# A change to a kernel

A Trainium2 kernel in raw Bass. Each change is traced through the code before it is run; then its result is given, and at the end why.

## The inputs

From the reference program:

~~~python
kernel_name = 'mk_adaln_d1_jaxref_r8_998096'
_drawn_inputs = setup_inputs
def setup_inputs(seed: int=0):
    np.random.seed(seed)
    _w = jnp.asarray
    def _L0_attn_setup():
        import jax, jax.numpy as jnp
        import numpy as np
        D_MODEL = 128
        NUM_HEADS = 16
        D_K = D_MODEL // NUM_HEADS
        ROPE_THETA = 10000.0
        def _apply_rope(t):
            S, dk = (t.shape[-2], t.shape[-1])
            inv_freq = 1.0 / ROPE_THETA ** (jnp.arange(0, dk, 2) / dk)
            angles = jnp.outer(jnp.arange(S), inv_freq)
            cos = jnp.repeat(jnp.cos(angles), 2, axis=-1).astype(t.dtype)
            sin = jnp.repeat(jnp.sin(angles), 2, axis=-1).astype(t.dtype)
            t_even = t[..., 0::2]
            t_odd = t[..., 1::2]
            t_rot = jnp.stack([-t_odd, t_even], axis=-1).reshape(t.shape)
            return t * cos + t_rot * sin
        key = jax.random.key(seed)
        kx, kq, kk, kv, ko = jax.random.split(key, 5)
        B, S = (4, 256)
        std = (2.0 / (D_MODEL + D_MODEL)) ** 0.5
        def w(k):
            return jax.random.truncated_normal(k, -3.0, 3.0, (D_MODEL, D_MODEL), jnp.float32) * std
        return {'x': jax.random.normal(kx, (B, S, D_MODEL), jnp.float32), 'Wq': w(kq), 'Wk': w(kk), 'Wv': w(kv), 'Wo': w(ko)}
    _L0_attn_in = _L0_attn_setup()
    def _L0_ffn_setup():
        import jax, jax.numpy as jnp
        import numpy as np
        import math
        N_EXP = 8
        TOP_K = 2
        CAPACITY_FACTOR = 1.25
        def _capacity(num_tokens):
            cap = math.floor(TOP_K * CAPACITY_FACTOR * num_tokens / N_EXP)
            cap += cap % 2
            return int(cap)
        key = jax.random.key(seed)
        k1, k2, k3, k4 = jax.random.split(key, 4)
        B, C, d = (4, 128, 128)
        x = jax.random.normal(k1, (B, C, d), dtype=jnp.float32)
        w_g = jax.random.normal(k2, (d, N_EXP), dtype=jnp.float32) * 0.02
        c_fc = jax.random.normal(k3, (N_EXP, d, 4 * d), dtype=jnp.float32) * 0.02
        c_proj = jax.random.normal(k4, (N_EXP, 4 * d, d), dtype=jnp.float32) * 0.02
        return {'x': x, 'w_g': w_g, 'c_fc': c_fc, 'c_proj': c_proj}
    _L0_ffn_in = _L0_ffn_setup()
    _L0_c = _w((lambda *s: np.random.randn(*s).astype(np.float32) * 0.05)(1, 128))
    _L0_wmod = _w((lambda *s: np.random.randn(*s).astype(np.float32) * 0.05)(128, 6 * 128) * 128 ** (-0.5))
    _d = {'L0_attn_x': _L0_attn_in['x'], 'L0_attn_Wq': _L0_attn_in['Wq'], 'L0_attn_Wk': _L0_attn_in['Wk'], 'L0_attn_Wv': _L0_attn_in['Wv'], 'L0_attn_Wo': _L0_attn_in['Wo'], 'L0_ffn_w_g': _L0_ffn_in['w_g'], 'L0_ffn_c_fc': _L0_ffn_in['c_fc'], 'L0_ffn_c_proj': _L0_ffn_in['c_proj'], 'L0_c': _L0_c, 'L0_wmod': _L0_wmod}
    _x0 = _d['L0_attn_x']
    _d['L0_attn_x'] = jax.random.normal(jax.random.fold_in(jax.random.key(seed), 1), (1, 2048, 128), dtype=_x0.dtype)
    del _x0
    return _d
def setup_inputs(seed=0):
    import zlib
    import numpy as np
    out = dict(_drawn_inputs(seed))
    spreads = {}
    factors = {'L0_attn_Wq': 2.929,
     'L0_attn_Wk': 2.835,
     'L0_ffn_w_g': 6.83,
     'L0_ffn_c_fc': 6.067,
     'L0_ffn_c_proj': 5.962}
    for name, (base, spread) in spreads.items():
        noise = np.random.default_rng([zlib.crc32(name.encode()), seed]).standard_normal(out[name].shape)
        drawn = base * np.exp(spread * noise) if base else spread * noise
        out[name] = jnp.asarray(drawn.astype(out[name].dtype))
    for name, factor in factors.items():
        out[name] = (out[name] * factor).astype(out[name].dtype)
    return out
~~~

## The kernel

This version passes the check below. Parts that the changes do not touch are left out, as marked.

~~~python
import numpy as np
import concourse.bass as bass
from concourse import mybir
from contextlib import ExitStack
P = 128
S = 2048
D = 128
H = 16
DK = D // H
NT = S // P
QB = 512
NB = S // QB
TB = QB // P
GH = 4
NG = H // GH
NPAIR = H // 2
E = 8
TOPK = 2
F = 4 * D
NF = F // P
CAP = 2 * int(1.25 * S) // E
CT = CAP // P
NSLOT = E * CAP
ROW = D + 2
NOWHERE = 1e6
SCALE = float(DK) ** -0.5
EPS = 1e-5
TERMS = [(0, 1), (0, 2), (0, 0), (1, 0), (2, 0), (1, 1)]
ROWS = DK * len(TERMS)
KROWS = ROWS + 3
DW = 2
AW = 3
PR = 16
D_KIND = ("mod", "q", "k", "max", "norm", "wo", "logit", "rank")
A_KIND = ("xt", "v", "negmax", "ot", "h2t", "score")
QW = 256
NC = S // QW
UT = QW // P
NU = NC * NG
MB = 4
def units():
    return [(c, g) for c in range(NC) for g in range(NG)]
def max_pieces(u):
    c, _ = units()[u]
    pieces = []
    for i in range(UT * c, UT * (c + 1)):
        b = i // TB
        pieces += [((a,), i, k0, QB) for k0 in range(0, QB * b, QB) for a in range(GH // 2)]
        keys = P * (i + 1) - QB * b
        if 2 * keys <= QB:
            pieces.append(((0, 1), i, QB * b, keys))
        else:
            pieces += [((a,), i, QB * b, keys) for a in range(GH // 2)]
    return pieces
def on_diagonal(u, kp):
    return kp == units()[u][0]
def key_columns(u, kp):
    return [(0, 0, QW), (QW, P, QW)] if on_diagonal(u, kp) else [(0, 0, QW), (QW, 0, QW)]
def score_columns(u, kp):
    at, lo, hi = key_columns(u, kp)[1]
    return at + hi - lo
BATCHES = [(TB * b, TB) for b in range(NB - 1)] + [(TB * (NB - 1), UT), (TB * (NB - 1) + UT, UT)]
BATCH_AFTER = {2 * b + 1: b for b in range(NB - 1)} | {NC - 2: NB - 1, NC - 1: NB}
ROUTES = [(0, TB * (NB - 1))] + BATCHES[NB - 1:]
LN_TILES = [slice(0, TB), slice(TB, 2 * TB), slice(2 * TB, NT)]
MAXR = ROUTES[0][1]
def epilogue(b):
    steps = [("norm", b, t) for t in range(0, BATCHES[b][1], 2)] + [("ot", b), ("wo", b), ("h2", b), ("h2t", b)]
    return steps + (routing(b - NB + 2) if b >= NB - 2 else [])
def routing(r):
    return [("logit", r), ("rank", r)] + [("scatter", r, m) for m in range(TOPK * ROUTES[r][1])]
def projections(b):
    steps = [("xn", b), ("xt", b), ("q", b), ("k", b)]
    if b >= 2:
        steps += [("split", b, n) for n in range(12)]
    return steps + [("v", b)]
LAUNCH_AT = {2: 4, 3: 12}
class Planner:
    ROW, COL, FULL = "row", "col", "full"
    SWITCH, DRAIN, SEEN = 0.1, 0.165, 0.095
    EXTRA = {"xt": (0.44, 0.65), "q": (1.72, 1.2), "k": (1.72, 1.2), "v": (0.86, 0.5), "norm": (0.88, 1.0),
             "ot": (0.44, 0.5), "wo": (0.86, 2.7), "h2t": (0.44, 0.65), "logit": (1.0, 5.0), "rank": (0.6, 6.0),
             "negmax": (0.12, 0.3)}
    def __init__(self):
# ... lines 85 to 87 left out
        self.pe = self.dve = self.act = self.pool = 0.0
        self.mode = self.ROW
        self.d_free, self.a_free = [0.0] * DW, [0.0] * AW
        self.nd = self.na = 0
# ... lines 92 to 96 left out
    def switch(self, mode):
        return self.SWITCH if mode != self.mode else 0.0
    def issue(self, mode, at, busy):
        self.mode = mode
        self.pe = at + busy
        return self.pe + self.DRAIN + self.SEEN
    def d_start(self, mode, ready=0.0):
        return max(self.pe + self.switch(mode), self.d_free[self.nd % DW], ready)
    def a_start(self, banks, mode, ready=0.0):
        return max([self.pe + self.switch(mode), ready] + [self.a_free[(self.na + n) % AW] for n in range(banks)])
    def d_use(self, seen, pace, last):
        start = max(self.dve, seen)
        self.dve = start + pace
        self.d_free[self.nd % DW] = start + last + 0.06
        self.nd += 1
    def a_use(self, seen, pace, last):
        start = max(self.act, seen)
        self.act = start + pace
        self.a_free[self.na % AW] = start + last + 0.06
        self.na += 1
        return start + last
    def piece(self, u, n, at):
        pairs, i, k0, keys = max_pieces(u)[n]
        masked = k0 + keys == P * (i + 1)
        columns = len(pairs) * keys
        seen = self.issue(self.ROW, at, columns / 2400 + 0.004 * len(pairs) + 0.112 * masked * len(pairs))
        self.d_use(seen, 0.064 + columns / 480, 0.155 + columns / 480)
        self.plan.append(("max", u, n))
        if n == len(max_pieces(u)) - 1:
            self.plan.append(("maxend", u))
            self.dve += 0.3
            self.pool = max(self.pool, self.dve + 0.1) + 1.5
            self.chains.append([self.pool + 0.1, [("negmax", u)]])
    def scores(self, u, kt, a, at):
        wide = score_columns(u, kt)
        seen = self.issue(self.ROW, at, wide / 2400 + 0.008 + 0.224 * on_diagonal(u, kt))
        for half in range(2):
            self.exp_end.append(self.a_use(seen, 0.05 + wide / 1200, 0.17 + wide / 1200) + 0.06)
        self.plan.append(("score", u, kt, a))
    def av_time(self, part):
        u, kt, n = part
        _, lo, hi = key_columns(u, kt)[n]
        return (hi - lo) / 600 - 0.02
# ... lines 140 to 153 left out
    def chain_start(self, chain):
        step = chain[1][0]
        if step[0] == "logit" and any(s[0] == "scatter" and s[1] < step[1] for c in self.chains for s in c[1]):
            return float("inf")
        if step[0] in D_KIND:
            return self.d_start(self.FULL, chain[0])
        if step[0] in A_KIND:
            return self.a_start(1, self.FULL, chain[0])
        return max(self.pe, chain[0])
# ... lines 163 to 186 left out
        chain[0] = end
        if not chain[1]:
            self.chains.remove(chain)
    def run(self):
# ... lines 191 to 193 left out
        while pieces or scores:
# ... lines 195 to 197 left out
            never = float("inf")
            at_max = self.d_start(self.ROW) if pieces else never
            if pieces and pieces[0][1] == 0 and pieces[0][0] % (2 * NG) == 0 and pieces[0][0] >= 4 * NG:
                at_max = max(at_max, self.rows_in.get(pieces[0][0] // (2 * NG), never))
            at_score = never
            if scores:
                u, kt, a = scores[0]
                t = len(self.exp_end)
                if u in self.score_ready and (t < PR or len(self.av_end) > (t - PR + 1) // GH):
                    at_score = self.a_start(2, self.ROW, self.score_ready[u])
                    if t >= PR:
                        at_score = max(at_score, self.av_end[(t - PR + 1) // GH] - 0.4)
            chain = min(self.chains, key=lambda c: (self.chain_start(c), c[0])) if self.chains else None
            at_chain = self.chain_start(chain) if chain else never
            at_av, end_av = never, never
            done = len(self.av_end)
            if groups and len(self.exp_end) >= GH * (done + 1):
# ... lines 215 to 217 left out
                end_av = at_av + self.av_time(groups[0]) + self.SWITCH
            soon = min(at_max, at_score, at_chain, at_av)
            if soon == never:
                raise ValueError("nothing can go on")
            if not pieces and soon > self.pe + 2 * WARM:
                self.plan.append(("warm",))
                self.issue(self.ROW, self.pe + self.switch(self.ROW), WARM)
                continue
            near = soon + NEAR
            if at_chain <= near and at_chain - chain[0] > AGE:
                self.chain_step(chain, at_chain)
            elif self.mode == self.COL and at_av <= near and groups[0][2] and end_av <= min(at_score, at_max) + JOIN:
                self.avs(groups.pop(0), at_av)
            elif at_score <= near and self.act - at_score < CALM:
# ... lines 232 to 236 left out
            elif at_score <= near:
                self.scores(*scores.pop(0), at_score)
            elif at_chain <= near and (at_chain + 0.5 < min(at_score, at_max) + LATE or at_chain + 0.5 < min(at_score, at_max) or chain[1][0][0] == "negmax"):
                self.chain_step(chain, at_chain)
            elif at_av <= near and (end_av <= at_score + LATE and end_av <= at_max + LATE_D or min(at_score, at_max) == never):
                self.avs(groups.pop(0), at_av)
            elif min(at_max, at_score, at_chain) < never and min(at_max, at_score, at_chain) <= soon + HOLD:
                if at_score <= min(at_max, at_chain):
                    self.scores(*scores.pop(0), at_score)
                elif at_max <= at_chain:
# ... lines 247 to 259 left out
        while self.chains:
            chain = min(self.chains, key=self.chain_start)
            self.chain_step(chain, self.chain_start(chain))
        return self.plan
NEAR, CALM, LATE, LATE_D, HOLD, JOIN = 0.05, 1.0, 0.3, -0.2, 0.2, -1.0
FLIGHT, AGE = 4.2, 3.0
AHEAD = 4
FLIGHT_EARLY, EARLY = 6.0, 16
WARM, WARM_FIRST = 0.22, 9
LOADS_FROM, GATES_FROM, ZEROS_FROM = 16, 23, 8
GET_AFTER = (1, 2)
# ... lines 271 to 288 left out
def block_kernel(nc, x, Wq, Wk, Wv, Wo, w_g, c_fc, c_proj, c, wmod, cos_t, sin_t, pad_t, out):
    f32, bf16, u32 = mybir.dt.float32, mybir.dt.bfloat16, mybir.dt.uint32
    ALU, ACT, AX = mybir.AluOpType, mybir.ActivationFunctionType, mybir.AxisListType
    st = Steps()
    plan, dring, aring = st.plan, st.dring, st.aring
    q_rows = nc.dram_tensor("q_rows", (H, ROWS, S), bf16)
    k_rows = nc.dram_tensor("k_rows", (H, ROWS, S), bf16)
    slots_x = nc.dram_tensor("slots_x", (NSLOT, ROW), f32)
    parts_y = nc.dram_tensor("parts_y", (TOPK * S, D), f32)
    ctx = ExitStack()
    with ctx:
        def sb(name, shape, dt=f32):
            return ctx.enter_context(nc.sbuf_tensor(name, shape, dt))
        def sem(name):
            return ctx.enter_context(nc.semaphore(name))
        X = sb("X", [P, NT, D])
        XN = sb("XN", [P, NT, ROW])
        hT = sb("hT", [P, S])
        KS = sb("KS", [P, NPAIR, S], bf16)
        QP = sb("QP", [P, NPAIR, 2, QB], bf16)
        VX = sb("VX", [P, NT, H, DK + 1])
        PRB = sb("PRB", [P, PR, QB])
        part_set = sb("part_set", [P, 2, 2, 3, QB], bf16)
        CS = sb("CS", [P, 2, S])
        W1 = CS[:, :, :].rearrange("p a s -> p (a s)").rearrange("p (e f) -> p e f", e=E)
        W2 = sb("W2", [P, E, NF, D])
        OT = sb("OT", [P, NG, QB])
        RT = sb("RT", [P, 2, 3, QB])
        wsb = sb("wsb", [P, 6, D])
        wg = sb("wg", [P, E])
        wm = W2[:, 0:2, :, :].rearrange("p e f d -> p (e f d)")[:, 0:6 * D]
        MODB = sb("MODB", [P, 2, D])
        modT = sb("modT", [P, 4])
        ccol = sb("ccol", [P, 4])
        silu_b = sb("silu_b", [P, P])
        sign = sb("sign", [P, D])
        stats = sb("stats", [P, NT, 6])
        mv = sb("mv", [P, 2, NT, 2])
        veps = sb("veps", [P, NT])
        half = sb("half", [P, NT])
        rstd = sb("rstd", [P, 2, NT])
        shift = sb("shift", [P, 2, NT])
        ident = sb("ident", [P, P])
        mask_i = sb("mask_i", [P, 2, P], bf16)
        mask_c = sb("mask_c", [P, 2, P], bf16)
        identb = mask_i[:, 0, :]
        before = sb("before", [P, P])
        ones = sb("ones", [P, P])
        mpart = sb("mpart", [P, MB, GH * UT, NB])
        mx = sb("mx", [P, MB, GH * UT])
        nm = sb("nm", [P, MB, 3, GH * UT])
        nmp = sb("nmp", [P, MB, UT, 2, 3, GH // 2], bf16)
        mrow = sb("mrow", [3 * GH, MB, QW], bf16)
        rl = sb("rl", [P, 2, H])
        LG = sb("LG", [P, MAXR, E])
        T8 = sb("T8", [P, MAXR, 8])
        I8 = sb("I8", [P, MAXR, 8], u32)
        io = sb("io", [P, E])
        idx_s, rk_s, keep_s = (sb(n, [P, TOPK * MAXR]) for n in ("idx_s", "rk_s", "keep_s"))
        OH_s, incl_s, before_s, restart = (sb(n, [P, E * TOPK * MAXR]) for n in ("OH_s", "incl_s", "before_s", "restart"))
        count = sb("count", [P, E, TOPK])
        restart_half = sb("restart_half", [P, E * TOPK * TB // 2])
        first_s = sb("first_s", [P, E * MAXR])
        taken = sb("taken", [P, MAXR])
        slot_s = sb("slot_s", [P, 3, TOPK * MAXR])
        put_at = sb("put_at", [P, 2, TOPK * MAXR], u32)
        back_to = sb("back_to", [P, E, CT], u32)
        row_id = sb("row_id", [P, TOPK, NT])
        row_u = sb("row_u", [P, TOPK, NT], u32)
        wt = sb("wt", [P, 3, MAXR])
        empty = sb("empty", [P, CT, ROW])[:, :, :]
        XK = sb("XK", [P, MAXR, ROW])
        On = sb("On", [P, TB, D])
        XK_late = RT[:, 0, :, :].rearrange("p r q -> p (r q)")[:, 0:(NT - MAXR) * ROW].rearrange("p (t d) -> p t d", d=ROW)
        OnT = sb("OnT", [P, QB])
        flat = KS[:, :, :].rearrange("p a s -> p (a s)").bitcast(f32)
        XB = flat[:, 0:2 * CT * ROW].rearrange("p (n t d) -> p n t d", n=2, t=CT)
        XBT = flat[:, 3 * CAP:5 * CAP].rearrange("p (n s) -> p n s", n=2)
        YB = flat[:, 5 * CAP:7 * CAP].rearrange("p (n t d) -> p n t d", n=2, t=CT)
        flatq = QP[:, :, :, :].rearrange("p h a s -> p (h a s)").bitcast(f32)
        flatp = PRB[:, :, :].rearrange("p a b -> p (a b)")
        HG = [half[:, 0:NF * CAP].rearrange("p (f s) -> p f s", f=NF) for half in (flatq, flatp[:, TOPK * NT * D:])]
        GY = flatp[:, 0:TOPK * NT * D].rearrange("p (k t d) -> p k t d", k=TOPK, t=NT)
        WK = ctx.enter_context(nc.psum_tensor("work", [P, 2 * DW, QB], f32))
        SC = [ctx.enter_context(nc.psum_tensor(f"score{i}", [P, QB], f32)) for i in range(3)]
        AV = ctx.enter_context(nc.psum_tensor("av", [P, QB], f32))
        mask_in = sem("mask_in")
        w_in, mod_in, ones_in, w2_in, w1_in = (
            sem(n) for n in ("w_in", "mod_in", "ones_in", "w2_in", "w1_in"))
        x_in = [sem(f"x_in{b}") for b in range(NB)]
        rope_in = [sem(f"rope_in{b}") for b in range(NB)]
        wm_in, wqk_in = sem("wm_in"), sem("wqk_in")
        first_part, first_rest = sem("first_part"), sem("first_rest")
        wg_in, zero_out, parts_zero = sem("wg_in"), sem("zero_out"), sem("parts_zero")
        qk_put = [sem(f"qk_put{b}") for b in range(NB)]
        qk_got = [sem(f"qk_got{b}") for b in range(NB)]
        qk_more = [sem(f"qk_more{b}") for b in range(NB)]
        m_got = [sem(f"m_got{i}") for i in range(MB)]
        const_ok = sem("const_ok")
        pool_step = sem("pool_step")
        dve_step = sem("dve_step")
        dve_const = sem("dve_const")
        act_silu = sem("act_silu")
        silu_ok = sem("silu_ok")
        rot_ok = sem("rot_ok")
        stats_ok, rstd_ok, xn_ok = sem("stats_ok"), sem("rstd_ok"), sem("xn_ok")
        modt_ok, modb_ok = sem("modt_ok"), sem("modb_ok")
        d_full, d_free = [sem(f"d_full{i}") for i in range(DW)], [sem(f"d_free{i}") for i in range(DW)]
        a_full, a_read = [sem(f"a_full{i}") for i in range(AW)], sem("a_read")
        roped, parts_ok = sem("roped"), sem("parts_ok")
        mx_ok, nmp_ok, mrow_ok = sem("mx_ok"), sem("nmp_ok"), sem("mrow_ok")
# ... lines 400 to 414 left out
        def wait_full(eng, step):
            if step[0] in D_KIND:
                r = dring[step]
                eng.wait_ge(d_full[r % DW], 2 * (r // DW + 1))
                return WK[:, 2 * (r % DW):2 * (r % DW) + 2, :]
            r = aring[step]
            eng.wait_ge(a_full[r % AW], r // AW + 1)
            return SC[r % AW]
        def wait_read(eng, step):
            if step[0] in D_KIND:
                eng.wait_ge(d_free[dring[step] % DW], dring[step] // DW + 1)
            else:
                eng.wait_ge(a_read, st.areads[step])
        def wait_bank(eng, r):
            kind, count = st.bank_use[r]
            eng.wait_ge(exped if kind == "exp" else a_read, count)
        def slot_free(step):
            return d_free[dring[step] % DW]
        def xk_tiles(first, nt):
            if first < MAXR:
                return XK[:, first:first + nt, :]
            return XK_late[:, first - MAXR:first - MAXR + nt, :]
        def norm_of(c):
            b = next(b for b, (first, nt) in enumerate(BATCHES) if first <= UT * c < first + nt)
            return ("norm", b, UT * c - BATCHES[b][0])
        def on_tile(b, t):
            return (BATCHES[b][0] + t) % TB
        def places(i, part):
            t = [t for t, term in enumerate(TERMS) if term[i] == part]
            step = t[1] - t[0] if len(t) > 1 else 1
            assert t == list(range(t[0], t[-1] + 1, step))
            return slice(t[0], t[-1] + 1, step), len(t)
        PUTS = 16 * 6
        def last_bank(t):
            return (AV[:, 0:D], SC[2][:, 0:D], WK[:, 0, 0:D], WK[:, 1, 0:D], WK[:, 2, 0:D])[t]
        def parts(which, b, r):
            return part_set[:, which, b % 2, r, :]
        def release(eng, s):
            eng.sem_inc(slot_free(s), 1)
# ... lines 454 to 456 left out
        def _(sp):
            x_t = x[0].rearrange("(t p) d -> p t d", p=P)
            def load_x(b):
                sp.dma_start(X[:, TB * b:TB * (b + 1), :], x_t[:, TB * b:TB * (b + 1), :]).then_inc(x_in[b], 16)
            def load_rope(b, n):
                cols = slice(QB * b, QB * (b + 1))
                sp.dma_start(CS[:, n, cols], (cos_t, sin_t)[n][:, cols]).then_inc(rope_in[b], 16)
# ... lines 464 to 484 left out
            def load_later():
                for b in range(2, NB):
                    load_rope(b, 0)
                    load_rope(b, 1)
                sp.dma_start(wg[:, :], w_g).then_inc(wg_in, 16)
            def put_rows(b):
                cols = slice(QB * b, QB * (b + 1))
                for n, (a, i) in enumerate((a, i) for a in range(3) for i in range(2)):
                    if b < 2:
                        sp.wait_ge(first_part, 6 * b + n + 1)
                    elif n == 0:
                        sp.wait_ge(parts_ok, 2 * (b - 1))
                    at, count = places(i, a)
                    sp.dma_start((q_rows, k_rows)[i].ap().rearrange("h (d t) s -> (h d) t s", d=DK)[:, at, cols],
                                 parts(i, b, a).rearrange("p (o s) -> p o s", o=1).to_broadcast([P, count, QB])
                                 ).then_inc(qk_put[b], 16)
            def get_rows(b, n):
                cols, pairs = slice(QB * b, QB * (b + 1)), slice(NPAIR // 2 * n, NPAIR // 2 * (n + 1))
                if n == 0:
                    sp.wait_ge(qk_put[b], PUTS)
                for par in range(2):
                    sp.dma_start(KS[64 * par:64 * par + ROWS, pairs, cols],
                                 k_pairs[par, :, pairs, cols]).then_inc((qk_got, qk_more)[n][b], 16)
                    if b < 2:
                        sp.dma_start(QP[64 * par:64 * par + ROWS, pairs, b, :],
                                     q_pairs[par, :, pairs, cols]).then_inc((qk_got, qk_more)[n][b], 16)
            def put_negmax(u):
                c, g = units()[u]
                sp.wait_ge(mrow_ok, u + 1)
                at = QW * (c % 2)
                for par in range(2):
                    sp.dma_start(QP[64 * par + ROWS:64 * par + KROWS, 2 * g:2 * g + 2, c // 2 % 2, at:at + QW],
                                 mrow[3 * GH // 2 * par:3 * GH // 2 * (par + 1), u % MB, :]).then_inc(m_got[u % MB], 16)
            def reload_q(b, t):
                sp.wait_ge(exped, t + 1)
                sp.wait_ge(qk_put[b], PUTS)
                for par in range(2):
                    sp.dma_start(QP[64 * par:64 * par + ROWS, :, b % 2, :],
                                 q_pairs[par, :, :, QB * b:QB * (b + 1)]).then_inc(qk_got[b], 16)
            def load_w2(n):
                two = slice(2 * n, 2 * n + 2)
                if n == 0:
                    sp.wait_ge(modb_ok, 2)
                sp.dma_start(W2[:, two, :, :], c_proj[two].rearrange("e (f p) d -> p e f d", p=P)).then_inc(w2_in, 16)
            def load_w1(n):
                two = slice(2 * n, 2 * n + 2)
                wait_read(sp, ("k", NB - 1))
                sp.dma_start(W1[:, two, :], c_fc[two].rearrange("e d f -> d e f")).then_inc(w1_in, 16)
            def fill_parts(n):
                rows = slice(n * CT * P, min((n + 1) * CT, TOPK * NT) * P)
                dst = parts_y[rows, :].rearrange("(t p) d -> p t d", p=P)
                sp.dma_start(dst, empty[:, 0:min(CT, TOPK * NT - n * CT), 0:D]).then_inc(parts_zero, 16)
            loads = [(load_w2, n) for n in range(E // 2)]
            loads += [(load_w1, n) for n in range(E // 2)] + [(fill_parts, n) for n in range(TOPK * NT // CT + 1)]
            went = 0
            reload_after = {}
            for b in range(2, NB):
                kp = 2 * (b - 1) - 1
                u = NG * (kp + 1) - 1
                last = ("score", u, kp, GH // 2 - 1)
                reload_after[max(last, ("split", b, 11), key=plan.index)] = (b, st.tile[u, kp, GH - 1])
            for s in plan:
                if s in (("rest", 0, 3), ("split", 2, 11), ("split", 3, 11)):
                    put_rows(s[1])
                    get_rows(s[1], 0)
                    get_rows(s[1], 1)
                elif s == ("rest", 1, 3):
                    put_rows(1)
                elif s[0] == "negmax":
                    put_negmax(s[1])
                    if s[1] in GET_AFTER:
                        get_rows(1, GET_AFTER.index(s[1]))
                    elif s[1] == GET_AFTER[-1] + 1:
                        load_later()
                    if s[1] >= LOADS_FROM:
                        for load, n in loads[went:went + 2]:
                            load(n)
                        went += 2
                if s in reload_after:
                    b, t = reload_after[s]
                    reload_q(b, t)
            assert went >= len(loads)
            sp.wait_ge(scattered, 16 * TOPK * NT)
            for e in range(E):
                if e >= 2:
                    sp.wait_ge(xbt_ps, e - 1)
                    sp.wait_ge(yb_ok, e - 1)
                sp.dma_start(XB[:, e % 2], slots_x[e * CAP:(e + 1) * CAP, :]
                             .rearrange("(t p) d -> p t d", p=P)).then_inc(xb_in[e % 2], 16)
            for i in range(2):
                sp.wait_ge(yb_out[i], 16 * CT * E // 2)
            parts_t = parts_y.ap().rearrange("(k t p) d -> p k t d", k=TOPK, p=P)
            for b in range(NB):
# ... lines 578 to 584 left out
            sp.wait_ge(out_done, 16 * NB)
        @block.gpsimd
        def _(pool):
            g = nc.gpsimd
            n = [0]
            def chain(ins):
                n[0] += 1
                ins.then_inc(pool_step, 1)
                pool.wait_ge(pool_step, n[0])
            g.memset(half[:, :], -0.5).then_inc(pool_step, 1)
            g.memset(ident[:, :], 0.0).then_inc(pool_step, 1)
            g.memset(identb, 0.0).then_inc(pool_step, 1)
            g.memset(mask_c[:, 0, :], 0.0).then_inc(pool_step, 1)
            n[0] = 4
            pool.wait_ge(pool_step, n[0])
            for m in (ident[:, :], identb):
                g.affine_select(out=m, in_=m, compare_op=ALU.not_equal, fill=1.0, base=0,
                                pattern=[[-1, P]], channel_multiplier=1).then_inc(pool_step, 1)
            g.affine_select(out=mask_c[:, 0, :], in_=mask_c[:, 0, :], compare_op=ALU.is_ge, fill=-1e30, base=0,
                            pattern=[[-1, P]], channel_multiplier=1).then_inc(pool_step, 1)
            n[0] += 3
            pool.wait_ge(pool_step, n[0])
            pool.sem_inc(const_ok, 1)
            def constants():
                g.memset(ones[:, :], 1.0).then_inc(pool_step, 1)
                n[0] += 1
                pool.wait_ge(pool_step, n[0])
                g.affine_select(out=before[:, :], in_=ones[:, :], compare_op=ALU.is_gt, fill=0.0, base=0,
                                pattern=[[1, P]], channel_multiplier=-1).then_inc(pool_step, 1)
                g.memset(VX[:, :, :, DK:DK + 1], 1.0).then_inc(pool_step, 1)
                n[0] += 2
                chain(g.iota(I8[:, 0, :], pattern=[[1, E]], base=0, channel_multiplier=0))
                chain(g.tensor_copy(io[:, :], I8[:, 0, :]))
                chain(g.iota(row_u[:, :, :], pattern=[[S, TOPK], [P, NT]], base=0, channel_multiplier=1))
                chain(g.tensor_copy(row_id[:, :, :], row_u[:, :, :]))
                chain(g.memset(restart_half[:, :], 1.0))
                chain(g.memset(restart_half[:, :].rearrange("p (n t) -> p n t", t=TB // 2)[:, :, 0:1], 0.0))
                chain(g.memset(restart[:, :], 1.0))
                chain(g.memset(restart[:, :].rearrange("p (n t) -> p n t", t=MAXR)[:, :, 0:1], 0.0))
                chain(g.tensor_copy(XN[:, :, D], row_id[:, 0, :]))
                pool.sem_inc(const_ok, 1)
            def rstd_of(which, tiles):
                chain(g.tensor_scalar(veps[:, tiles], mv[:, which, tiles, 1], EPS, None, ALU.add))
                chain(g.tensor_tensor(rstd[:, which, tiles], veps[:, tiles], half[:, tiles], ALU.pow))
                if which == 0 and tiles.start == 0:
                    pool.sem_inc(rstd_ok, 1)
                    return
                chain(g.tensor_tensor(shift[:, which, tiles], mv[:, which, tiles, 0], rstd[:, which, tiles], ALU.mult))
                g.tensor_scalar(shift[:, which, tiles], shift[:, which, tiles], -1.0, 1.0,
                                ALU.mult, ALU.mult).then_inc(rstd_ok, 1)
            gates = 0
            for s in plan:
                if s[0] == "ln":
                    b = s[1]
                    pool.wait_ge(stats_ok, b + 1)
                    rstd_of(0, LN_TILES[b])
                    if b == 0:
                        constants()
                elif s == ("mod", 1):
                    pool.wait_ge(modb_ok, 2)
                    for i in range(2):
                        chain(g.tensor_scalar(sign[:, :], MODB[:, i, :], 0.0, 2.0, ALU.is_ge, ALU.mult))
                        chain(g.tensor_scalar(sign[:, :], sign[:, :], -1.0, 1.0, ALU.add, ALU.mult))
                        chain(g.tensor_tensor(MODB[:, i, :], MODB[:, i, :], sign[:, :], ALU.mult))
                        chain(g.tensor_scalar(MODB[:, i, :], MODB[:, i, :], 0.25, 1.0, ALU.max, ALU.mult))
                        chain(g.tensor_tensor(MODB[:, i, :], MODB[:, i, :], sign[:, :], ALU.mult))
                    pool.wait_ge(w_in, 16 * 2)
                    g.tensor_tensor(wsb[:, 3, :], wsb[:, 3, :], MODB[:, 0, :], ALU.mult).then_inc(wo_ok, 1)
                elif s[0] == "split":
                    _, b, part = s
                    stage, i = part // 2, part % 2
                    r, d1 = RT[:, i, 2, :], RT[:, i, 0, :]
                    if stage == 0:
                        wait_read(pool, ("k" if i else "q", b))
                        if i == 0:
                            pool.wait_ge(qk_put[b - 2], PUTS)
                        chain(g.tensor_tensor(r, RT[:, i, 0, :], RT[:, i, 1, :], ALU.add))
                    elif stage in (1, 3):
                        chain(g.tensor_scalar(parts(i, b, stage // 2), (r, d1)[stage // 2], 1.0, 1.0, ALU.mult, ALU.mult))
                    elif stage in (2, 4):
                        src, dst = (r, d1) if stage == 2 else (d1, r)
                        chain(g.tensor_tensor(dst, src, parts(i, b, stage // 2 - 1), ALU.subtract))
                    else:
                        g.tensor_scalar(parts(i, b, 2), r, 1.0, 1.0, ALU.mult, ALU.mult).then_inc(parts_ok, 1)
                elif s[0] == "maxend":
                    u = s[1]
                    pool.wait_ge(mx_ok, u + 1)
                    if u >= MB:
                        pool.wait_ge(mrow_ok, u - MB + 1)
                    nm_r = [nm[:, u % MB, r, :] for r in range(3)]
                    nmp_r = [nmp[:, u % MB, :, :, r, :].rearrange("p i n a -> p a n i") for r in range(3)]
                    by_head = [x.rearrange("p (a n i) -> p a n i", n=2, i=UT) for x in nm_r]
                    chain(g.tensor_scalar(nm_r[0], mx[:, u % MB, :], -1.0, 1.0, ALU.mult, ALU.mult))
                    for r in range(2):
                        chain(g.tensor_copy(nmp_r[r], by_head[r]))
                        chain(g.tensor_tensor(by_head[r + 1], by_head[r], nmp_r[r], ALU.subtract))
                    g.tensor_copy(nmp_r[2], by_head[2]).then_inc(nmp_ok, 1)
                    if 0 <= u - ZEROS_FROM < E:
                        pool.wait_ge(dve_const, 2)
                        e = u - ZEROS_FROM
                        pool.dma_start(slots_x[e * CAP:(e + 1) * CAP, :].rearrange("(p t) d -> p t d", p=P),
                                       empty).then_inc(zero_out, 16)
                elif s[0] == "score":
                    _, u, kp, a = s
                    if u >= GATES_FROM and gates < E:
                        if gates == 0:
                            pool.wait_ge(w2_in, 16 * E // 2)
                        g.tensor_tensor(W2[:, gates], W2[:, gates],
                                        MODB[:, 1:2, :].to_broadcast([P, NF, D]), ALU.mult).then_inc(w2_ok, 1)
                        gates += 1
                elif s[0] == "h2":
                    b = s[1]
                    first, nt = BATCHES[b]
                    pool.wait_ge(stats2_ok, first + nt)
                    rstd_of(1, slice(first, first + nt))
                elif s[0] == "h2t":
                    b = s[1]
                    first, nt = BATCHES[b]
                    tiles = slice(first, first + nt)
                    own = xk_tiles(first, nt)
                    pool.wait_ge(h2_ok, b + 1)
                    g.tensor_copy(own[:, :, 0:D], XN[:, tiles, 0:D]).then_inc(xk_ok, 1)
                    g.tensor_copy(own[:, :, D], row_id[:, 1, tiles]).then_inc(xk_ok, 1)
                elif s[0] == "scatter":
                    _, b, m = s
                    first, nt = ROUTES[b]
                    if m == 0:
                        pool.wait_ge(rows_ok, b + 1)
                        pool.wait_ge(zero_out, 16 * E)
                    if b >= 1 and m == 0:
                        pool.wait_ge(scattered, 16 * (TOPK * first))
                    k, t = 1 - m // nt, m % nt
                    row = XN[:, first + t, :] if k == 0 else xk_tiles(first + t, 1)[:, 0, :]
                    g.indirect_dma_start(out=slots_x[:, :],
                                         out_offset=bass.IndirectOffsetOnAxis(
                                             ap=put_at[:, b % 2, k * nt + t:k * nt + t + 1], axis=0),
                                         in_=row, in_offset=None, bounds_check=NSLOT - 1,
                                         oob_is_err=False).then_inc(scattered, 16)
            pool.wait_ge(parts_zero, 16 * (TOPK * NT // CT + 1))
            for e in range(E):
                if e < E - 1:
                    pool.wait_ge(yb_ok, e + 1)
                for t in range(CT):
                    if e == E - 1:
                        pool.wait_ge(last_ok, t + 1)
                    g.indirect_dma_start(out=parts_y[:, :],
                                         out_offset=bass.IndirectOffsetOnAxis(ap=back_to[:, e, t:t + 1], axis=0),
                                         in_=YB[:, e % 2, t, :], in_offset=None, bounds_check=TOPK * S - 1,
                                         oob_is_err=False).then_inc(yb_out[e % 2], 16)
        @block.scalar
        def _(act):
            a = nc.scalar
            act.wait_ge(mod_in, 16)
            a.activation(ccol[:, 1:2], ccol[:, 0:1], ACT.Exp, scale=-1.0).then_inc(act_silu, 1)
            for s in plan:
                if s[0] == "xt":
                    b = s[1]
                    w = wait_full(act, s)
                    act.wait_ge(modt_ok, 4)
                    a.activation(hT[:, QB * b:QB * (b + 1)], w[:, 0:QB], ACT.Identity, bias=modT[:, 0:1],
                                 scale=modT[:, 1:2]).then_inc(a_read, 1)
                elif s[0] == "xn" and s[1] >= 1:
                    b = s[1]
                    act.wait_ge(rstd_ok, 2 if b == 1 else 3)
                    for t in range(TB * b, TB * (b + 1)):
                        a.activation(XN[:, t, 0:D], X[:, t, :], ACT.Identity, bias=shift[:, 0, t:t + 1],
                                     scale=rstd[:, 0, t:t + 1]).then_inc(xn_ok, 1)
                elif s[0] == "h2":
# ... lines 753 to 756 left out
                    for t in range(first, first + nt):
                        last = a.activation(XN[:, t, 0:D], X[:, t, :], ACT.Identity, bias=shift[:, 1, t:t + 1],
                                            scale=rstd[:, 1, t:t + 1])
                    last.then_inc(h2_ok, 1)
# ... lines 761 to 828 left out
        def _(dve):
            v = nc.vector
            n = [0]
            def chain(ins):
                n[0] += 1
                ins.then_inc(dve_step, 1)
                dve.wait_ge(dve_step, n[0])
            for s in plan:
                kind = s[0]
                if kind == "ln":
# ... lines 839 to 853 left out
                    for t in range(TB) if b == 0 else ():
                        v.tensor_scalar(XN[:, t, 0:D], X[:, t, :], mv[:, 0, t, 0:1], rstd[:, 0, t:t + 1],
                                        ALU.subtract, ALU.mult).then_inc(xn_ok, 1)
                    if b == 0:
# ... lines 858 to 860 left out
                        chain(v.tensor_tensor(ccol[:, 1:2], ccol[:, 0:1], ccol[:, 3:4], ALU.mult))
                        v.tensor_copy(silu_b[:, :], ccol[:, 1:2].to_broadcast([P, P])).then_inc(silu_ok, 1)
                        dve.wait_ge(wqk_in, 16 * 2)
                        for i in range(2):
                            src = wsb[:, i, :].rearrange("p (n two) -> p n two", two=2)
                            dst = wsb[:, 4 + i, :].rearrange("p (n two) -> p n two", two=2)
                            v.tensor_scalar(dst[:, :, 0], src[:, :, 1], -1.0, None, ALU.mult).then_inc(rot_ok, 1)
                            v.tensor_copy(dst[:, :, 1], src[:, :, 0]).then_inc(rot_ok, 1)
                elif kind == "mod":
                    w = wait_full(dve, s)[:, 0, :]
# ... lines 871 to 896 left out
                elif kind == "rest":
                    _, b, m = s
                    r, i = m // 2, m % 2
                    src, dst = RT[:, i, (2, 0)[r], :], RT[:, i, (0, 2)[r], :]
                    dve.wait_ge(first_part, 6 * b + m + 1)
                    v.tensor_tensor(dst, src, parts(i, b, r), ALU.subtract).then_inc(first_rest, 1)
                    if s == ("rest", 0, 3):
                        v.memset(AV[:, :], 0.0).then_inc(dve_const, 1)
                    elif s == ("rest", 1, 3):
                        chain(v.memset(empty, 0.0))
                        v.memset(empty[:, :, D:D + 1], NOWHERE).then_inc(dve_const, 1)
                elif kind == "max":
                    _, u, m = s
# ... lines 910 to 926 left out
                elif kind == "norm":
# ... lines 928 to 934 left out
                    v.tensor_tensor(On[:, at:at + 2, :].rearrange("p n (h d) -> p n h d", h=H), strips[:, :, :, 0:DK],
                                    rl[:, :, :].rearrange("p n (h o) -> p n h o", o=1).to_broadcast([P, 2, H, DK]),
                                    ALU.mult).then_inc(slot_free(s), 1)
                elif kind == "wo":
# ... lines 939 to 951 left out
                elif kind == "logit":
# ... lines 953 to 969 left out
                    v.tensor_tensor(OH_s[:, 0:E * TOPK * nt].rearrange("p (e n) -> p e n", e=E),
                                    idx.rearrange("p (o n) -> p o n", o=1).to_broadcast([P, E, TOPK * nt]),
                                    io[:, :].rearrange("p (e o) -> p e o", o=1).to_broadcast([P, E, TOPK * nt]),
                                    ALU.is_equal).then_inc(oh_ok, 1)
                elif kind == "rank":
                    b = s[1]
                    first_tile, nt = ROUTES[b]
                    tiles = slice(first_tile, first_tile + nt)
                    own = xk_tiles(first_tile, nt)
                    w = wait_full(dve, s)[:, 0, :]
                    flat_n = E * TOPK * nt
# ... lines 981 to 990 left out
                    if b >= 1:
                        chain(v.tensor_tensor(incl, incl, count[:, :, :].rearrange("p e (k o) -> p e k o", o=1)
                                              .to_broadcast([P, E, TOPK, nt]), ALU.add))
                    v.tensor_copy(count[:, :, :], incl[:, :, :, nt - 1]).then_inc(dve_step, 1)
                    v.tensor_tensor(earlier, fl, total, ALU.subtract).then_inc(dve_step, 1)
# ... lines 996 to 1000 left out
                    v.tensor_reduce(rk_s[:, 0:TOPK * nt], earlier.rearrange("p (e n) -> p n e", e=E), AX.X,
                                    ALU.add).then_inc(dve_step, 1)
                    v.tensor_tensor(first, choice[:, :, 1, :], count[:, :, 0:1].to_broadcast([P, E, nt]),
                                    ALU.mult).then_inc(dve_step, 1)
                    n[0] += 2
# ... lines 1006 to 1029 left out
                    chain(v.tensor_scalar(wt[:, 2, 0:nt], wt[:, 1, 0:nt], 1.0, None, ALU.add))
                    chain(v.reciprocal(XN[:, tiles, D + 1], wt[:, 2, 0:nt]))
                    chain(v.tensor_tensor(own[:, :, D + 1], XN[:, tiles, D + 1], wt[:, 1, 0:nt], ALU.mult))
                    dve.sem_inc(rows_ok, 1)
            for e in range(E + 1):
# ... lines 1035 to 1046 left out
                if e == E:
                    dve.wait_ge(yb_out[(E - 1) % 2], 16 * CT * ((E - 1) // 2))
                    for t in range(CT):
                        dve.wait_ge(last_ps, t + 1)
                        v.tensor_tensor(YB[:, (E - 1) % 2, t, :], last_bank(t),
                                        XB[:, (E - 1) % 2, t, D + 1:D + 2].to_broadcast([P, D]),
                                        ALU.mult).then_inc(last_ok, 1)
                elif e >= 1:
                    f = e - 1
                    dve.wait_ge(down_ps, f + 1)
                    if f >= 2:
                        dve.wait_ge(yb_out[f % 2], 16 * CT * (f // 2))
                    v.tensor_tensor(YB[:, f % 2, 0:4, :], AV[:, :].rearrange("p (t d) -> p t d", t=4),
                                    XB[:, f % 2, 0:4, D + 1:D + 2].to_broadcast([P, 4, D]), ALU.mult).then_inc(dve_step, 1)
                    v.tensor_tensor(YB[:, f % 2, 4, :], SC[2][:, 0:D],
                                    XB[:, f % 2, 4, D + 1:D + 2].to_broadcast([P, D]), ALU.mult).then_inc(dve_step, 1)
                    n[0] += 2
                    dve.wait_ge(dve_step, n[0])
# ... lines 1065 to 1071 left out
        def _(pe):
            t_ = nc.tensor
            def take(step):
                r = dring[step]
                if r >= DW:
                    pe.wait_ge(d_free[r % DW], r // DW)
                return WK[:, 2 * (r % DW):2 * (r % DW) + 2, :], d_full[r % DW]
            def take_bank(step, n=0):
                r = aring[step] + n
                if r >= AW:
                    wait_bank(pe, r - AW)
                return SC[r % AW], a_full[r % AW]
            def warm(r):
                if r >= DW:
                    pe.wait_ge(d_free[r % DW], r // DW)
                t_.matmul(WK[:, 2 * (r % DW), :], parts(0, 2, 0)[0:ROWS, 0:P], parts(0, 2, 0)[0:ROWS, :], start=True, stop=True)
            pe.wait_ge(const_ok, 1)
            used = 0
            for s in plan:
# ... lines 1091 to 1108 left out
                elif kind == "xt":
# ... lines 1110 to 1112 left out
                    for t in range(TB):
                        last = t_.transpose(w[:, t * P:(t + 1) * P], XN[:, TB * b + t, 0:D], ident[:, :])
                    last.then_inc(ok, 1)
                elif kind in ("q", "k"):
# ... lines 1117 to 1238 left out
                elif kind == "h2t":
# ... lines 1240 to 1242 left out
                    for t in range(BATCHES[b][1]):
                        last = t_.transpose(w[:, t * P:(t + 1) * P], XN[:, BATCHES[b][0] + t, 0:D], ident[:, :])
                    last.then_inc(ok, 1)
                elif kind == "logit":
# ... lines 1247 to 1264 left out
            def turn(e):
                pe.wait_ge(xb_in[e % 2], 16 * (e // 2 + 1))
                if e == 0:
                    pe.wait_ge(exped, len(st.tile))
                else:
                    pe.wait_ge(xbt_ok, 2 * e)
                for t in range(CT):
                    dst = SC[0][:, t * P:(t + 1) * P] if t < 4 else SC[1][:, 0:P]
                    last = t_.transpose(dst, XB[:, e % 2, t, 0:D], ident[:, :])
                last.then_inc(xbt_ps, 1)
            for r in range(len(dring) - DW, len(dring)):
# ... lines 1276 to 1280 left out
            pe.wait_ge(evaced, NU)
            pe.wait_ge(scattered, 16 * TOPK * NT)
            for _ in range(WARM_FIRST):
                warm(used)
            turn(0)
            for e in range(E):
# ... lines 1287 to 1299 left out
                if e >= 1:
                    pe.wait_ge(yb_ok, e)
                for t in range(CT):
                    dst = AV[:, t * D:(t + 1) * D] if t < 4 else SC[2][:, 0:D]
                    if e == E - 1:
                        dst = last_bank(t)
                    for f in range(NF):
                        last = t_.matmul(dst, HG[e % 2][:, f, t * P:(t + 1) * P], W2[:, e, f, :],
                                         start=(f == 0), stop=(f == NF - 1))
                    if e == E - 1:
# ... lines 1310 to 1312 left out
_INS = ["L0_attn_x", "L0_attn_Wq", "L0_attn_Wk", "L0_attn_Wv", "L0_attn_Wo", "L0_ffn_w_g", "L0_ffn_c_fc",
        "L0_ffn_c_proj", "L0_c", "L0_wmod"]
def rotary_tables():
    inv = (1.0 / np.float32(10000.0) ** (np.arange(0, DK, 2, dtype=np.float32) / np.float32(DK))).astype(np.float32)
    ang = np.outer(np.arange(S, dtype=np.float32), inv).astype(np.float32)
    cos, sin = (np.repeat(f(ang).astype(np.float32), 2, axis=-1).T for f in (np.cos, np.sin))
    return np.ascontiguousarray(np.tile(cos, (H, 1))), np.ascontiguousarray(np.tile(sin, (H, 1)))
def kernel(**inputs):
# ... lines 1321 to 1332 left out
    for name, a in arrays.items():
        args.append(nc.dram_tensor(name, a.shape, _mybir.dt.from_np(a.dtype), kind="ExternalInput").ap())
    args.append(nc.dram_tensor("out_dram", (1, S, D), _mybir.dt.float32, kind="ExternalOutput").ap())
# ... lines 1336 to 1339 left out
~~~

## The check

Each version is built for the chip and then run in the instruction-level simulator with its race detector on. The run must end, and the outputs must be finite and agree with the reference within bounds. A version can fail by a data race, a semaphore race, a deadlock, NaN or inf, wrong values, a read of memory that it has not written, or a refusal by the build. The simulator fills memory that was never written with NaN and refuses most reads of bytes that still belong to an earlier tile.

## Change 1, to the kernel above

~~~diff
--- before.py
+++ after.py
@@ -21,7 +21,7 @@
 CAP = 2 * int(1.25 * S) // E
 CT = CAP // P
 NSLOT = E * CAP
-ROW = D + 2
+ROW = D + 16
 NOWHERE = 1e6
 SCALE = float(DK) ** -0.5
 EPS = 1e-5
@@ -356,7 +356,7 @@
         row_id = sb("row_id", [P, TOPK, NT])
         row_u = sb("row_u", [P, TOPK, NT], u32)
         wt = sb("wt", [P, 3, MAXR])
-        empty = sb("empty", [P, CT, ROW])[:, :, :]
+        empty = sb("empty", [P, 1, ROW])[:, :, :]
         XK = sb("XK", [P, MAXR, ROW])
         On = sb("On", [P, TB, D])
         XK_late = RT[:, 0, :, :].rearrange("p r q -> p (r q)")[:, 0:(NT - MAXR) * ROW].rearrange("p (t d) -> p t d", d=ROW)
@@ -533,7 +533,7 @@
             def fill_parts(n):
                 rows = slice(n * CT * P, min((n + 1) * CT, TOPK * NT) * P)
                 dst = parts_y[rows, :].rearrange("(t p) d -> p t d", p=P)
-                sp.dma_start(dst, empty[:, 0:min(CT, TOPK * NT - n * CT), 0:D]).then_inc(parts_zero, 16)
+                sp.dma_start(dst, empty[:, :, 0:D].to_broadcast([P, min(CT, TOPK * NT - n * CT), D])).then_inc(parts_zero, 16)
             loads = [(load_w2, n) for n in range(E // 2)]
             loads += [(load_w1, n) for n in range(E // 2)] + [(fill_parts, n) for n in range(TOPK * NT // CT + 1)]
             went = 0
@@ -622,6 +622,7 @@
                 chain(g.memset(restart[:, :], 1.0))
                 chain(g.memset(restart[:, :].rearrange("p (n t) -> p n t", t=MAXR)[:, :, 0:1], 0.0))
                 chain(g.tensor_copy(XN[:, :, D], row_id[:, 0, :]))
+                chain(g.memset(XN[:, :, D + 2:ROW], 0.0))
                 pool.sem_inc(const_ok, 1)
             def rstd_of(which, tiles):
                 chain(g.tensor_scalar(veps[:, tiles], mv[:, which, tiles, 1], EPS, None, ALU.add))
@@ -683,7 +684,7 @@
                         pool.wait_ge(dve_const, 2)
                         e = u - ZEROS_FROM
                         pool.dma_start(slots_x[e * CAP:(e + 1) * CAP, :].rearrange("(p t) d -> p t d", p=P),
-                                       empty).then_inc(zero_out, 16)
+                                       empty.to_broadcast([P, CT, ROW])).then_inc(zero_out, 16)
                 elif s[0] == "score":
                     _, u, kp, a = s
                     if u >= GATES_FROM and gates < E:
@@ -703,6 +704,7 @@
                     tiles = slice(first, first + nt)
                     own = xk_tiles(first, nt)
                     pool.wait_ge(h2_ok, b + 1)
+                    chain(g.memset(own[:, :, D + 2:ROW], 0.0))
                     g.tensor_copy(own[:, :, 0:D], XN[:, tiles, 0:D]).then_inc(xk_ok, 1)
                     g.tensor_copy(own[:, :, D], row_id[:, 1, tiles]).then_inc(xk_ok, 1)
                 elif s[0] == "scatter":
~~~

### Trace

1. The hunks in order.
 - `ROW = D + 16`: 130 becomes 144. It shapes XN, XK, XK_late, XB, `empty` and DRAM `slots_x`.
 - `empty` shrinks from [P, 5, 130] to [P, 1, 144].
 - `fill_parts` reads `empty[:, :, 0:D]` broadcast (SP queue, `parts_zero`).
 - `constants()` gains a chained Pool memset of `XN[:, :, D + 2:ROW]`.
 - The `slots_x` fill reads `empty` broadcast to [P, CT, ROW] (Pool queue, `zero_out`).
 - `h2t` gains a chained Pool memset of `own[:, :, D + 2:ROW]`.

2. Constants: CAP = 2*2560//8 = 640, CT = 5, NSLOT = 5120, NT = 16, MAXR = 12. BATCHES are (0,4), (4,4), (8,4), (12,2), (14,2). Growth per partition: XN 16*14*4 = +896 bytes, XK 12*14*4 = +672, `empty` 576 - 2600 = -2024. The net is -456 bytes, so space does not become an issue.

3. Do the aliased views still fit? XB is `flat[:, 0:2 * CT * ROW]`, now 0..1440. XBT starts at 3*640 = 1920 and YB at 3200, so nothing overlaps. The rearrangement gives d = 1440/10 = 144. XK_late takes 4*144 = 576 of the 1536 elements in `RT[:, 0]`. It stops inside `RT[:, 0, 1]`, where the old view of 520 also stopped. Both views divide evenly.

4. Are the newly covered alias bytes free? XB's elements 1300..1440 are KS pair 1, columns 552 to 831. Before loading XB, SP does `sp.wait_ge(scattered, 16 * TOPK * NT)`. The last scatters need `rows_ok` from the last rank, which follows the last batch's attention output, so the score matmuls reading KS have ended. For XK_late, RT[:, 0, 1, 8:64] is last read by Pool's split stage 0 at b = 3, an add inside `chain(...)`, so complete before later Pool work. The unchained last split reads `RT[:, i, 2, :]`, outside the view. Closed.

5. Is `empty` initialised over all its bytes? DVE does `chain(v.memset(empty, 0.0))`, now 144 elements, then sets column D to NOWHERE and increments `dve_const`. The first memset is waited for before the second. Pool waits for `dve_const` 2 at u = 8 before its first fill. Every broadcast row then carries zeros, NOWHERE at D, and zeros through 143, the same fill as before for the columns used.

6. SP's `fill_parts` has no wait on `dve_const` of its own. Is it ordered? Loads start only at negmax 16, after `mrow_ok` 17. That follows Pool's `nmp_ok` for u = 16, which Pool issues after passing the `dve_const` wait at u = 8. Ordered.

7. Broadcast shapes: the `parts_y` destination for n = 0 is rows 0..640, [P, 5, 128], and for n = 6 rows 3840..4096, [P, 2, 128]. The source counts are min(5, 32-5n) = 5 and 2. They match. The `slots_x` destination for each e is [P, 5, 144], equal to `[P, CT, ROW]`. A zero step is only on the source; the Trainium skill's DMA page says a source may repeat and a destination may not. Partition stays dim 0. The slots fill makes at most 640 runs over 16 engines, about 40 each. No descriptor problem.

8. XN padding: `XN[:, :, D + 2:ROW]` is [P, 16, 14] fp32 in SBUF, legal for Pool. DVE and Scalar write `XN[:, t, 0:D]`, DVE writes D+1 in rank, and Pool writes D. None touches 130..143. The indirect DMA reads whole 144-element rows, is issued later by Pool, and the memset was waited for through `pool_step`. Written before read.

9. XK padding: for b = 0, own = XK[:, 0:4], for b = 2 XK[:, 8:12], for b = 3 XK_late[0:2], for b = 4 XK_late[2:4]. All 16 tiles get 130..143 written before their scatter. Column 0:D, D and D+1 writers are disjoint from it. Could b = 4's memset hit data that a b = 3 scatter reads? It touches other tiles, so no.

10. Is Pool's count still exact? Each added `chain` adds one to both `n[0]` and `pool_step`. The `n[0] += 2` before the iota is caught by the next chain. Neither new chain waits on another engine, so no cycle arises.

11. Scatter: `slots_x[:, :]` has row length 144 and `in_` is [P, 144]; `bounds_check=NSLOT - 1` counts rows. XB load is [P, 5, 144] on both sides. Readers use 0:D and D+1 by name. Lines 1035 to 1046, which presumably read column D, are left out, as are parts of rank; no verdict is drawn from them.

12. No fault remains. The riskiest new access is the whole-row scatter from XK_late and XN over the padding columns, closed by `chain(g.memset(own[:, :, D + 2:ROW], 0.0))` and its XN counterpart. The forecast is a pass.

Verdict before the run: it passes the check (chance of passing: 91 in 100).

### Result

The version passed the check. It also gave the right result on a Trainium2 chip.

## Why change 1 passed

A near version read memory that it had not written, or went out of bounds:

~~~text
RuntimeError: Attempt to read data for sbuf tensor XK (id: 64) accessed memory that's partially uninitialized
~~~

From that version to this one:

~~~diff
--- before.py
+++ after.py
@@ -623,4 +623,5 @@
                 chain(g.memset(restart[:, :].rearrange("p (n t) -> p n t", t=MAXR)[:, :, 0:1], 0.0))
                 chain(g.tensor_copy(XN[:, :, D], row_id[:, 0, :]))
+                chain(g.memset(XN[:, :, D + 2:ROW], 0.0))
                 pool.sem_inc(const_ok, 1)
             def rstd_of(which, tiles):
@@ -704,4 +705,5 @@
                     own = xk_tiles(first, nt)
                     pool.wait_ge(h2_ok, b + 1)
+                    chain(g.memset(own[:, :, D + 2:ROW], 0.0))
                     g.tensor_copy(own[:, :, 0:D], XN[:, tiles, 0:D]).then_inc(xk_ok, 1)
                     g.tensor_copy(own[:, :, D], row_id[:, 1, tiles]).then_inc(xk_ok, 1)
~~~

With `ROW = D + 16`, each routed row carries 14 columns, 130 to 143, that no named writer fills. Yet the scatter moves whole rows: `row = XN[:, first + t, :] if k == 0 else xk_tiles(first + t, 1)[:, 0, :]`. The other writers cover `0:D`, `D` and `D + 1` only. Two chained Pool memsets close the gap: `XN[:, :, D + 2:ROW]` once in `constants()`, and `own[:, :, D + 2:ROW]` in every `h2t` before that batch's scatters. `chain` waits on `pool_step`, so both have completed before Pool issues an indirect DMA.

The near version lacks exactly these two lines. Its message names `XK` as partially uninitialized, and the printed loop fits: `k = 1 - m // nt` gives k = 1 at m = 0, so the first scatter of route 0 takes its row from `XK`. A stop at `XN` without its memset is not run, because the simulator stopped at `XK` first.

The deciding rule, that a source holding unwritten bytes is refused, comes from the message. The shrunken `empty` is safe too: DVE sets all 144 columns before `dve_const`, and its zero step stands only on a DMA source, which the Trainium skill's DMA page allows.

The trace in hindsight. The forecast was right. Steps 8 and 9 decided it: they list the writers of each column range and find columns 130 to 143 written in all 16 tiles of `XN` and in the 12 tiles of `XK` plus the 4 of `XK_late`. Recounted: 896 + 672 - 2024 = -456 bytes, `XB` ends at 1440 below 1920, and `XK_late` needs 576 of 1536 elements. Step 4 on the end of the score reads and step 6 on what raises `mrow_ok` leaned partly on left-out lines, as step 11 admits for its own part. The result settles those doubts for the simulated run, and the chip run gave the right values.

To carry over. When a row that is copied whole is widened, list the writer of every new column in each buffer that can be the source, aliased late tiles included, and check that the write has completed before the first whole-row DMA that reads it.
